# A change to a kernel

A Trainium2 kernel in Tile. Each change is traced through the code before it is run; then its result is given, and at the end why.

## The inputs

From the reference program:

~~~python
kernel_name = 'mk_decoder_preln_d2_seqx_r4_3b2358'
~~~

The reference program's inputs, by name, type and shape:

~~~text
x: float32 [16, 112, 512]
ctx_2048: float32 [16, 375, 512]
mask_BxSx4224_bf0: bool [16, 112, 1056]
L0_attn_weight_qkv: float32 [768, 512]
L0_attn_weight_proj: float32 [512, 512]
L0_xattn_ln_w: float32 [512]
L0_xattn_ln_b: float32 [512]
L0_xattn_wq: float32 [2048, 512]
L0_xattn_wq_scale: float32 []
L0_xattn_q_in_scale: float32 [512]
L0_xattn_wqx: float32 [2048, 512]
L0_xattn_wqx_scale: float32 []
L0_xattn_qx_in_scale: float32 [512]
L0_xattn_wk: float32 [1024, 512]
L0_xattn_wk_scale: float32 []
L0_xattn_k_in_scale: float32 [512]
L0_xattn_wv: float32 [1024, 512]
L0_xattn_wv_scale: float32 []
L0_xattn_v_in_scale: float32 [512]
L0_xattn_w_kv_x: float32 [2048, 512]
L0_xattn_qln_w: float32 [128]
L0_xattn_qln_b: float32 [128]
L0_xattn_kln_w: float32 [128]
L0_xattn_kln_b: float32 [128]
L0_xattn_qxln_w: float32 [128]
L0_xattn_qxln_b: float32 [128]
L0_xattn_kxln_w: float32 [128]
L0_xattn_kxln_b: float32 [128]
L0_xattn_wproj: float32 [512, 4096]
L0_xattn_proj_w_scale: float32 []
L0_xattn_proj_in_scale: float32 []
L0_xattn_proj_smooth: float32 [4096]
L0_ffn_gate_w: float32 [512, 8]
L0_ffn_w1: float32 [8, 512, 448]
L0_ffn_w2: float32 [8, 448, 512]
L0_ffn_w3: float32 [8, 512, 448]
L0_ffn_sw1: float32 [512, 448]
L0_ffn_sw2: float32 [448, 512]
L0_ffn_sw3: float32 [512, 448]
L0_ffn_expert_bias: float32 [8]
L1_attn_Wq: float32 [512, 512]
L1_attn_bq: float32 [512]
L1_attn_Wk: float32 [512, 512]
L1_attn_bk: float32 [512]
L1_attn_Wv: float32 [512, 512]
L1_attn_bv: float32 [512]
L1_attn_Wo: float32 [512, 512]
L1_attn_bo: float32 [512]
L1_xattn_wq: float32 [512, 512]
L1_xattn_wk: float32 [512, 512]
L1_xattn_wv: float32 [512, 512]
L1_xattn_wo: float32 [512, 512]
L1_ffn_W_up: float32 [2048, 512]
L1_ffn_W_gate: float32 [2048, 512]
L1_ffn_W_down: float32 [512, 2048]
~~~

## The kernel

This version passes the check below. Parts that the changes do not touch are left out, as marked.

~~~python
import math
from contextlib import ExitStack
import concourse.bass as bass
import concourse.tile as tile
from concourse import mybir
from concourse._compat import with_exitstack
from concourse.masks import make_identity
F32 = mybir.dt.float32
BF16 = mybir.dt.bfloat16
U16 = mybir.dt.uint16
AF = mybir.ActivationFunctionType
ALU = mybir.AluOpType
AX = mybir.AxisListType
PSUM = bass.MemoryType.PSUM
DRAM = bass.MemoryType.DRAM
P = 128
B, S, D = 16, 112, 512
SC = 375
CC = 125
NCH = 3
KC = D // P
GB = 4
NB = B // GB
NT = GB * S
E, HID = 8, 448
HC = 112
FQ = 4
SLOTS, SLOT = 4, 6144
NEG = -1.0e30
EPS = 1e-5
ROUND = 1.5 * 2.0**23
FP8_MAX = 448.0
V_LNW, V_LNB, V_INS, V_QLN, V_KLN, V_QXLN, V_KXLN, V_SMOOTH, V_BQ, V_BK, V_END = (
    0, 4, 8, 24, 26, 28, 30, 32, 64, 68, 72,
)
S_WQ, S_WK, S_WV, S_WQX, S_PIN, S_PW, S_END = 0, 1, 2, 3, 4, 5, 6
def bc(ap, shape):
    return ap.to_broadcast(shape)
class Ctx:
    pass
def chunks(slot, at, c, n, rows=P):
    return slot[:rows, at : at + c * n].rearrange("p (c n) -> p c n", c=c)
def row_stats(k, rows, t):
    nc, n = k.nc, len(rows)
    st = k.small.tile([t, n, 6], F32, tag="bn_st", name="bn_st")
    mv = k.small.tile([t, n, 2], F32, tag="bn_mv", name="bn_mv")
    rs = k.small.tile([t, n], F32, tag="bn_rs", name="bn_rs")
    for i, r in enumerate(rows):
        nc.vector.bn_stats(st[:, i, :], r)
        nc.vector.bn_aggr(mv[:, i, :], st[:, i, :])
    nc.scalar.activation(rs, mv[:, :, 1], AF.Sqrt, bias=k.eps[:t])
    nc.vector.reciprocal(rs, rs)
    return mv, rs
def normalize(k, dst, src, mv, rs, i):
    k.nc.vector.tensor_scalar(
        dst, src, mv[:, i, 0:1], rs[:, i : i + 1], ALU.subtract, ALU.mult
    )
def transposed(k, src, t):
    ps = k.psum.tile([P, KC, t], F32, tag="tr", name="ps_xt", bufs=2)
    for c in range(KC):
        k.nc.tensor.transpose(ps[:, c, :], src[:, c * P : (c + 1) * P], k.ident[:t, :t])
    return ps
def block_xt(k, wk, rows, t):
    nc = k.nc
    xt = wk.tile([P, KC, len(rows) * t], F32, tag="xt", name="xt", bufs=2)
    mv, rs = row_stats(k, rows, t)
    for i, r in enumerate(rows):
        xn = wk.tile([t, D], F32, tag="xn", name="xn", bufs=2)
        normalize(k, xn, r, mv, rs, i)
        nc.scalar.copy(xt[:, :, i * t : (i + 1) * t], transposed(k, xn, t))
    return xt
def softmax_rows(k, wk, ps, t, n, kk, scale, mask):
    nc = k.nc
    sc = wk.tile([t, n, kk], F32, tag="sm_s", name="sm_s", bufs=3)
    mx = k.small.tile([t, n], F32, tag="sm_m", name="sm_m")
    sm = k.small.tile([t, n], F32, tag="sm_d", name="sm_d")
# ... lines 77 to 80 left out
        src, scale = sc, 1.0
    else:
        src = ps
    nc.vector.tensor_reduce(mx, src, AX.X, ALU.max)
    nc.vector.tensor_tensor(sc, src, bc(mx.unsqueeze(2), [t, n, kk]), ALU.subtract)
    nc.scalar.activation(sc, sc, AF.Exp, scale=scale)
# ... lines 87 to 90 left out
def narrow_heads(k, wk, xt, t, ng, qw, q_evac, kw, k_evac, v_of, scale, mask):
    nc, n = k.nc, ng * t
    at = wk.tile([P, KC, GB * t], F32, tag="at", name="at", bufs=2)
    for g in range(KC):
        qp = k.psum.tile([P, 512], F32, tag="mm", name="ps_q", bufs=3)
# ... lines 96 to 99 left out
        qt = wk.tile([P, GB * t], F32, tag="qt", name="qt", bufs=2)
        q_evac(qt[:, :n], qp[:, :n], g)
        kp = k.psum.tile([P, 512], F32, tag="mm", name="ps_k", bufs=3)
# ... lines 103 to 113 left out
        for i in range(ng):
            tok = slice(i * t, (i + 1) * t)
            ps = k.psum.tile([t, 4, t], F32, tag="sc", name="ps_s", bufs=2)
            nc.tensor.matmul(ps, qt[:, tok], kd[:, :, tok], start=True, stop=True)
            pr = softmax_rows(k, wk, ps, t, 4, t, scale, mask)
            pt = k.psum.tile([t, 4, t], F32, tag="tr", name="ps_pt", bufs=2)
            for j in range(4):
                nc.tensor.transpose(pt[:, j, :], pr[:, j, :], k.ident[:t, :t])
            ptt = wk.tile([t, 4, t], F32, tag="ptt", name="ptt", bufs=2)
            nc.scalar.copy(ptt, pt)
            av = k.psum.tile([P, t], F32, tag="acc", name="ps_av", bufs=1)
# ... lines 125 to 131 left out
def out_rows(k, at, w, i, t, nk=KC):
    po = k.psum.tile([t, D], F32, tag="mm", name="ps_o", bufs=3)
    for c in range(nk):
        k.nc.tensor.matmul(
            po, at[:, c, i * t : (i + 1) * t], w[:, c, :], start=c == 0, stop=c == nk - 1
        )
    return po
def diagonals(k, pool, n):
    k.diag, k.n_diag = [], 0
    for i in range(2):
        kd = pool.tile([P, 4, n], F32, tag=f"kd{i}", name=f"kd{i}")
        k.nc.gpsimd.memset(kd, 0.0)
        k.diag.append(kd)
def stage_attn0(k):
    nc, slot = k.nc, k.slots["attn0", 0]
# ... lines 147 to 150 left out
    with k.tc.tile_pool(name="s1", bufs=1) as wk:
        mask = wk.tile([P, P], F32, tag="mask", name="mask")
# ... lines 153 to 162 left out
        diagonals(k, wk, GB * P)
        def keep(dst, src, *_):
            nc.scalar.copy(dst, src)
        def keep_k(dst, src, g, j):
            (nc.vector.tensor_copy if j % 2 else nc.scalar.copy)(dst, src)
        total = B * S // P
        rows = [k.x_rows[:, i, :] for i in range(total)]
        for i, row in enumerate(rows):
            nc.scalar.dma_start(out=row, in_=k.a["x_sb"][i * P : (i + 1) * P, :])
        for t0 in range(0, total, GB):
            ng = min(GB, total - t0)
            xt = block_xt(k, wk, rows[t0 : t0 + ng], P)
            vn = wk.tile([P, GB, P], F32, tag="vn", name="vn", bufs=2)
            for i in range(ng):
                pv = k.psum.tile([P, P], F32, tag="mm", name="ps_v", bufs=3)
# ... lines 178 to 198 left out
def load_residual(k):
    rows = k.x_dram.rearrange("(s b) d -> b s d", b=B)
    for b in range(B):
        k.nc.sync.dma_start(out=k.x[:, b, :], in_=rows[b])
def to_fp8(k, y, m, t):
    nc = k.nc
    nc.vector.tensor_scalar(y, y, FP8_MAX, -FP8_MAX, ALU.min, ALU.max)
    nc.vector.tensor_scalar(m.bitcast(U16), y.bitcast(U16), 0x7F80, None, ALU.bitwise_and)
    nc.vector.tensor_scalar(m, m, 2.0**-6, 1.5 * 2.0**20, ALU.max, ALU.mult)
    nc.vector.tensor_tensor(t, y, m, ALU.add)
    nc.vector.tensor_tensor(t, t, m, ALU.subtract)
def head_norm(k, wk, x, t, n):
    nc = k.nc
    mean = k.small.tile([t, n], F32, tag=f"hn_m{n}", name="hn_m")
    var = k.small.tile([t, n], F32, tag=f"hn_v{n}", name="hn_v")
    sq = wk.tile([t, n, P], F32, tag="sq", name="sq", bufs=1)
# ... lines 215 to 221 left out
    nc.gpsimd.tensor_tensor(x, x, bc(var.unsqueeze(2), [t, n, P]), ALU.mult)
def scaled_shift(k, dst, src, at):
    k.nc.scalar.activation(
        dst, src, AF.Identity, bias=k.vec[:, at + 1 : at + 2], scale=k.vec[:, at : at + 1]
    )
def project_heads(k, wk, av, acc, wp, h0, first, last):
    nc = k.nc
    y = wk.tile([P, 4, S], BF16, tag="cat_y", name="cat_y", bufs=2)
    m = wk.tile([P, 4, S], BF16, tag="cat_m", name="cat_m", bufs=2)
    t = wk.tile([P, 4, S], F32, tag="cat_t", name="cat_t", bufs=2)
    nc.vector.tensor_tensor(
        y, av, bc(k.r_smooth[:, h0 : h0 + 4].unsqueeze(2), [P, 4, S]), ALU.mult
    )
    to_fp8(k, y, m, t)
    for h in range(4):
        nc.tensor.matmul(
            acc, t[:, h, :], wp[:, h, :], start=first and h == 0, stop=last and h == 3
        )
def add_scaled(k, b, acc):
    k.nc.vector.scalar_tensor_tensor(
        k.x[:, b, :], acc, k.c_proj[:S], k.x[:, b, :], ALU.mult, ALU.add
    )
def stage_fp8_self(k):
    nc = k.nc
    slots = [k.slots["self", q] for q in range(4)]
    with k.tc.tile_pool(name="s2a", bufs=1) as wk:
        for b in range(B):
            z = k.x[:, b, :]
            for i in range(2):
                mv, rs = row_stats(k, [z], S)
                xn = wk.tile([S, D], F32, tag=f"xn{i}", name=f"xn{i}", bufs=2)
# ... lines 253 to 255 left out
            ln = wk.tile([P, KC, S], F32, tag="ln", name="ln", bufs=2)
# ... lines 257 to 260 left out
            y = wk.tile(sh, BF16, tag="xq_y", name="xq_y")
            m = wk.tile(sh, BF16, tag="xq_m", name="xq_m")
            xq = wk.tile(sh, F32, tag="xq", name="xq", bufs=2)
# ... lines 264 to 268 left out
            acc = k.psum.tile([S, D], F32, tag="acc", name="ps_acc", bufs=1)
            for q in range(4):
# ... lines 271 to 274 left out
                qk = wk.tile([S, 6, P], F32, tag="qk", name="qk", bufs=2)
                v = wk.tile([S, 2, P], F32, tag="v", name="v", bufs=2)
                pq = k.psum.tile([S, 512], F32, tag="mm", name="ps_q", bufs=3)
# ... lines 278 to 283 left out
                pkv = k.psum.tile([S, 4, P], F32, tag="mm", name="ps_kv", bufs=3)
# ... lines 285 to 297 left out
                qt = wk.tile([P, 4, S], F32, tag="qt", name="qt", bufs=2)
                kt = wk.tile([P, 2, S], F32, tag="kt", name="kt", bufs=2)
                for dst, h0, n, at in ((qt, 0, 4, V_QLN), (kt, 4, 2, V_KLN)):
                    ps = k.psum.tile([P, n, S], F32, tag="tr", name="ps_t", bufs=2)
# ... lines 302 to 304 left out
                ps = k.psum.tile([S, 4, S], F32, tag="sc", name="ps_s", bufs=2)
# ... lines 306 to 310 left out
                pt = k.psum.tile([S, 4, S], F32, tag="tr", name="ps_pt", bufs=2)
                for h in range(4):
                    nc.tensor.transpose(pt[:, h, :], pr[:, h, :], k.ident[:S, :S])
                ptt = wk.tile([S, 4, S], F32, tag="ptt", name="ptt", bufs=2)
                nc.scalar.copy(ptt, pt)
                av = k.psum.tile([P, 4, S], F32, tag="mm", name="ps_av", bufs=3)
# ... lines 317 to 325 left out
def exp_rows(k, dst, src, scale, sums):
    nc, t = k.nc, dst.shape[0]
    mx = k.small.tile([t, 1], F32, tag="ex_m", name="ex_m", bufs=4)
    nc.vector.tensor_reduce(mx, src, AX.X, ALU.max)
    nc.vector.tensor_scalar(mx, mx, -scale, None, ALU.mult)
    nc.scalar.activation(dst, src, AF.Exp, bias=mx, scale=scale, accum_out=sums)
def stage_fp8_cross(k):
    nc = k.nc
    slots = [k.slots["cross", q] for q in range(4)]
    scale = 1.0 / math.sqrt(P)
    with k.tc.tile_pool(name="s2b", bufs=1) as wk:
        for b in range(B):
            xq = wk.tile([P, KC, S], F32, tag="xq", name="xq", bufs=2)
            nc.sync.dma_start(out=xq, in_=k.xqx_dram[b])
            ct = wk.tile([P, KC, SC], F32, tag="ct", name="ct", bufs=2)
            nc.sync.dma_start(out=ct, in_=k.a["ctx_t"][b])
            acc = k.psum.tile([S, D], F32, tag="acc", name="ps_acc", bufs=1)
            for q in range(4):
# ... lines 344 to 346 left out
                qn = wk.tile([S, 4, P], F32, tag="qn", name="qn", bufs=2)
                kn = wk.tile([CC, 2 * NCH, P], F32, tag="kn", name="kn", bufs=2)
                vn = wk.tile([CC, NCH, 2, P], F32, tag="vn", name="vn", bufs=2)
                pq = k.psum.tile([S, 512], F32, tag="mm", name="ps_q", bufs=3)
# ... lines 351 to 356 left out
                for ch in range(NCH):
                    pkv = k.psum.tile([CC, 4, P], F32, tag="mm", name="ps_kv", bufs=3)
# ... lines 359 to 367 left out
                qt = wk.tile([P, 4, S], F32, tag="qt", name="qt", bufs=2)
                ps = k.psum.tile([P, 4, S], F32, tag="tr", name="ps_t", bufs=2)
# ... lines 370 to 372 left out
                kt = wk.tile([P, 2, SC], F32, tag="kt", name="kt", bufs=2)
                for g in range(2):
                    ps = k.psum.tile([P, NCH, CC], F32, tag="tr", name="ps_t", bufs=2)
# ... lines 376 to 380 left out
                sums = k.small.tile([S, 4], F32, tag="cx_s", name="cx_s")
                heads = []
                for h in range(4):
                    ps = k.psum.tile([S, SC], F32, tag="sc", name="ps_s", bufs=2)
                    nc.tensor.matmul(ps, qt[:, h, :], kt[:, h // 2, :], start=True, stop=True)
                    pr = wk.tile([S, SC], F32, tag="pr", name="pr", bufs=6)
                    exp_rows(k, pr, ps, scale, sums[:, h : h + 1])
                    heads.append(pr)
                nc.vector.reciprocal(sums, sums)
                for h in range(4):
                    nc.vector.tensor_scalar(
                        heads[h], heads[h], sums[:, h : h + 1], None, ALU.mult
                    )
                ptt = wk.tile([CC, NCH, 4, S], F32, tag="ptt", name="ptt", bufs=1)
                for ch in range(NCH):
                    pt = k.psum.tile([CC, 4, S], F32, tag="tr", name="ps_pt", bufs=2)
                    for h in range(4):
                        nc.tensor.transpose(
                            pt[:, h, :], heads[h][:, ch * CC : (ch + 1) * CC], k.ident[:S, :S]
                        )
                    nc.scalar.copy(ptt[:, ch], pt)
                av = k.psum.tile([P, 4, S], F32, tag="mm", name="ps_av", bufs=3)
                for g in range(2):
                    for ch in range(NCH):
# ... lines 405 to 408 left out
                        )
                project_heads(k, wk, av, acc, wp, 16 + 4 * q, q == 0, q == 3)
                if b == B - 1:
                    load_next(k)
            add_scaled(k, b, acc)
def gates(k, wk, xts, gt):
    nc = k.nc
    gw = wk.tile([P, KC, E], F32, tag="gw", name="gw")
    nc.sync.dma_start(out=gw, in_=k.a["L0_ffn_gate_w"].rearrange("(c p) e -> p c e", p=P))
    bias = wk.tile([S, E], F32, tag="gbias", name="gbias")
    nc.sync.dma_start(out=bias, in_=k.a["gate_bias"].partition_broadcast(S))
    sh = [S, B, E]
    new = lambda n: wk.tile(sh, F32, tag=n, name=n)
    one = lambda n: wk.tile([S, B], F32, tag=n, name=n)
    io, s, bs, eq, c, sel = (new(f"g_{n}") for n in ("io", "s", "bs", "eq", "c", "sel"))
    m, d = one("g_m"), one("g_d")
    nc.gpsimd.iota(
        io, pattern=[[0, B], [1, E]], base=0, channel_multiplier=0,
        allow_small_or_imprecise_dtypes=True,
    )
    ps = k.psum.tile(sh, F32, tag="acc", name="ps_g", bufs=1)
    for b in range(B):
        for c4 in range(KC):
            nc.tensor.matmul(
                ps[:, b, :], xts[:, c4, b * S : (b + 1) * S], gw[:, c4, :],
                start=c4 == 0, stop=c4 == KC - 1,
            )
    wide = lambda v: bc(v.unsqueeze(2), sh)
    nc.vector.tensor_reduce(m, ps, AX.X, ALU.max)
    nc.vector.tensor_tensor(s, ps, wide(m), ALU.subtract)
    nc.scalar.activation(s, s, AF.Exp)
    nc.vector.tensor_reduce(d, s, AX.X, ALU.add)
    nc.vector.reciprocal(d, d)
    nc.vector.tensor_tensor(s, s, wide(d), ALU.mult)
    nc.vector.tensor_tensor(bs, s, bc(bias.unsqueeze(1), sh), ALU.add)
    for i in range(2):
        nc.vector.tensor_reduce(m, bs, AX.X, ALU.max)
        nc.vector.tensor_tensor(eq, bs, wide(m), ALU.is_equal)
        nc.vector.scalar_tensor_tensor(c, eq, -64.0, io, ALU.mult, ALU.add)
        nc.vector.tensor_reduce(d, c, AX.X, ALU.min)
        nc.vector.tensor_tensor(eq, c, wide(d), ALU.is_equal)
        if i == 0:
            nc.vector.tensor_copy(sel, eq)
            nc.vector.scalar_tensor_tensor(bs, eq, NEG, bs, ALU.mult, ALU.add)
        else:
            nc.vector.tensor_tensor(sel, sel, eq, ALU.add)
    nc.vector.tensor_tensor(s, s, sel, ALU.mult)
    for g in range(NB):
        pt = k.psum.tile([E, NT], F32, tag="tr", name="ps_gt", bufs=2)
        for i in range(GB):
            nc.tensor.transpose(
                pt[:, i * S : (i + 1) * S], s[:, g * GB + i, :], k.ident[:S, :S]
            )
        nc.vector.tensor_copy(gt[:, g * NT : (g + 1) * NT], pt)
def stage_moe(k):
    nc = k.nc
    with k.tc.tile_pool(name="s3", bufs=1) as wk:
        xt = wk.tile([P, KC, B * S], F32, tag="xts", name="xts")
        for g in range(NB):
            rows = [k.x[:, g * GB + i, :] for i in range(GB)]
            mv, rs = row_stats(k, rows, S)
            for i in range(GB):
                b = g * GB + i
                xn = wk.tile([S, D], F32, tag="xn", name="xn", bufs=2)
                normalize(k, xn, rows[i], mv, rs, i)
                nc.scalar.copy(xt[:, :, b * S : (b + 1) * S], transposed(k, xn, S))
        pick = wk.tile([E, E, P], F32, tag="pick", name="pick")
        nc.gpsimd.memset(pick, 1.0)
        nc.gpsimd.affine_select(
            out=pick, in_=pick, pattern=[[-1, E], [0, P]], compare_op=ALU.is_equal, fill=0.0,
            base=0, channel_multiplier=1,
        )
        gt = wk.tile([E, B * S], F32, tag="gt", name="gt")
        for e in range(-1, E):
            slot = k.slots["expert", e]
            if e == 0:
                gates(k, wk, xt, gt)
            w1 = chunks(slot, 0, KC, HID)
            w3 = chunks(slot, KC * HID, KC, HID)
            w2 = chunks(slot, 2 * KC * HID, 4, D, HC)
            for g in range(NB):
                tok = slice(g * NT, (g + 1) * NT)
                xs = xt[:, :, tok]
                if e >= 0:
                    pg = k.psum.tile([P, NT], F32, tag="acc", name="ps_pg", bufs=1)
                    nc.tensor.matmul(pg, pick[:, e, :], gt[:, tok], start=True, stop=True)
                    xs = wk.tile([P, KC, NT], F32, tag="xs", name="xs", bufs=2)
                    nc.vector.tensor_tensor(
                        xs, xt[:, :, tok], bc(pg.unsqueeze(1), [P, KC, NT]), ALU.mult
                    )
                h = wk.tile([HC, 4, NT], F32, tag="h", name="h", bufs=2)
                for f in range(4):
                    cols = slice(f * HC, (f + 1) * HC)
                    p1 = k.psum.tile([HC, NT], F32, tag="sc", name="ps_1", bufs=2)
                    p3 = k.psum.tile([HC, NT], F32, tag="tr", name="ps_3", bufs=2)
                    for pp, w in ((p1, w1), (p3, w3)):
                        for c in range(KC):
                            nc.tensor.matmul(
                                pp, w[:, c, cols], xs[:, c, :], start=c == 0, stop=c == 3
                            )
                    sl = wk.tile([HC, NT], F32, tag="xn", name="sl", bufs=2)
                    nc.scalar.activation(sl, p1, AF.Silu)
                    nc.vector.tensor_tensor(h[:, f, :], sl, p3, ALU.mult)
                for i in range(GB):
                    b = g * GB + i
                    po = out_rows(k, h, w2, i, S, 4)
                    nc.vector.tensor_tensor(k.x[:, b, :], k.x[:, b, :], po, ALU.add)
            load_next(k)
def stage_attn1(k):
    nc = k.nc
    wq, wkk = (chunks(k.slots["attn1", 0], 2048 * i, KC, D) for i in range(2))
    wv, wo = (chunks(k.slots["attn1", 1], 2048 * i, KC, D) for i in range(2))
    root = 1.0 / math.sqrt(math.sqrt(32.0))
    with k.tc.tile_pool(name="s4", bufs=1) as wk:
        mask = wk.tile([S, S], F32, tag="mask", name="mask")
        nc.gpsimd.memset(mask, 0.0)
        nc.gpsimd.affine_select(
            out=mask, in_=mask, pattern=[[-1, S]], compare_op=ALU.is_ge, fill=NEG,
            base=0, channel_multiplier=1,
        )
        rows = wk.tile([S, 2, D], F32, tag="rows", name="rows")
        nc.sync.dma_start(out=rows, in_=k.a["attn1_rows"].partition_broadcast(S))
        diagonals(k, wk, NT)
        def q_evac(dst, src, g):
            nc.vector.tensor_scalar(
                dst, src, k.vec[:, V_BQ + g : V_BQ + g + 1], root, ALU.add, ALU.mult
            )
        def k_evac(dst, src, g, j):
            bias = k.vec[32 * j : 32 * j + 32, V_BK + g : V_BK + g + 1]
            nc.vector.tensor_scalar(dst, src, bias, root, ALU.add, ALU.mult)
        for g in range(NB):
            xt = block_xt(k, wk, [k.x[:, g * GB + i, :] for i in range(GB)], S)
            vn = wk.tile([S, GB, D], F32, tag="vn", name="vn")
            for i in range(GB):
                pv = out_rows(k, xt, wv, i, S)
                nc.vector.tensor_tensor(vn[:, i, :], pv, rows[:, 0, :], ALU.add)
            at = narrow_heads(
                k, wk, xt, S, GB,
                lambda c, h: wq[:, c, h * P : (h + 1) * P], q_evac,
                lambda c, h: wkk[:, c, h * P : (h + 1) * P], k_evac,
                lambda i, h, j: vn[:, i, h * P + 32 * j : h * P + 32 * j + 32],
                1.0, mask,
            )
            for i in range(GB):
                b = g * GB + i
                po = out_rows(k, at, wo, i, S)
                ob = wk.tile([S, D], F32, tag="ob", name="ob", bufs=2)
                nc.vector.tensor_tensor(ob, po, rows[:, 1, :], ALU.add)
                nc.gpsimd.tensor_tensor(k.x[:, b, :], k.x[:, b, :], ob, ALU.add)
    load_next(k)
    load_next(k)
def stage_cross1(k):
# ... lines 561 to 563 left out
    scale = 1.0 / math.sqrt(D)
    with k.tc.tile_pool(name="s5", bufs=1) as wk:
        for g in range(NB):
            xt = block_xt(k, wk, [k.x[:, g * GB + i, :] for i in range(GB)], S)
            qt = wk.tile([P, KC, NT], F32, tag="qt", name="qt")
            kt = wk.tile([P, KC, NT], F32, tag="kt", name="kt")
            for n, (dst, w) in enumerate(((qt, wq), (kt, wkk))):
                for f in range(KC):
                    pp = k.psum.tile([P, NT], F32, tag="mm", name="ps_p", bufs=3)
# ... lines 573 to 580 left out
            for i in range(GB):
                b = g * GB + i
                tok = slice(i * S, (i + 1) * S)
                ct = wk.tile([P, KC, SC], F32, tag="ct", name="ct", bufs=2)
                nc.sync.dma_start(out=ct, in_=k.a["ctx_t"][b])
                cn = wk.tile([CC, NCH, D], F32, tag="cn", name="cn", bufs=2)
# ... lines 587 to 589 left out
                vn = wk.tile([S, D], F32, tag="vn", name="vn", bufs=2)
                nc.scalar.copy(vn, out_rows(k, xt, wv, i, S))
                ps = k.psum.tile([S, SC + S], F32, tag="sc", name="ps_s", bufs=2)
# ... lines 593 to 600 left out
                pr = wk.tile([S, SC + S], F32, tag="pr", name="pr", bufs=2)
                sums = k.small.tile([S, 1], F32, tag="c1_s", name="c1_s")
# ... lines 603 to 605 left out
                pt = k.psum.tile([CC, 4, S], F32, tag="tr", name="ps_pt", bufs=2)
# ... lines 607 to 611 left out
                ptt = wk.tile([CC, 4, S], F32, tag="ptt", name="ptt", bufs=2)
                nc.scalar.copy(ptt[:, :NCH, :], pt[:, :NCH, :])
                nc.vector.tensor_copy(ptt[:S, NCH, :], pt[:S, NCH, :])
                av = k.psum.tile([P, KC, S], F32, tag="acc", name="ps_av", bufs=1)
# ... lines 616 to 624 left out
                at = wk.tile([P, KC, S], F32, tag="at", name="at", bufs=2)
# ... lines 626 to 629 left out
def stage_ffn(k):
    nc = k.nc
    slots = [k.slots["ffn", q] for q in range(FQ)]
    with k.tc.tile_pool(name="s6", bufs=1) as wk:
        sums = wk.tile([P, 3, FQ], F32, tag="sums", name="sums")
# ... lines 635 to 639 left out
        tot = wk.tile([P, 3], F32, tag="tot", name="tot")
        nc.vector.tensor_reduce(tot, sums, AX.X, ALU.add)
        ones = wk.tile([P, P], F32, tag="ones", name="ones")
        nc.gpsimd.memset(ones, 1.0)
        pt = k.psum.tile([P, 3], F32, tag="acc", name="ps_tot", bufs=1)
        nc.tensor.matmul(pt, ones, tot, start=True, stop=True)
        sc = wk.tile([P, 3], F32, tag="scale", name="scale")
        rc = wk.tile([P, 3], F32, tag="rscale", name="rscale")
        nc.vector.tensor_scalar(sc, pt, 1.0 / (4 * D * D), 1e-8, ALU.mult, ALU.add)
        nc.vector.reciprocal(rc, sc)
        def ternary(q, m):
            w = slots[q][:, 2048 * m : 2048 * (m + 1)]
            t = wk.tile([P, 2048], F32, tag="tern", name="tern", bufs=2)
            nc.vector.tensor_scalar(t, w, rc[:, m : m + 1], ROUND, ALU.mult, ALU.add)
            nc.vector.tensor_scalar(t, t, ROUND, 1.0, ALU.subtract, ALU.min)
            nc.vector.tensor_scalar(t, t, -1.0, sc[:, m : m + 1], ALU.max, ALU.mult)
            nc.gpsimd.tensor_tensor(t, t, w, ALU.subtract)
            nc.gpsimd.tensor_tensor(w, w, t, ALU.add)
        for g in range(NB):
            xt = block_xt(k, wk, [k.x[:, g * GB + i, :] for i in range(GB)], S)
            hs = []
            for q in range(FQ):
# ... lines 662 to 666 left out
                h = wk.tile([P, 4, NT], F32, tag="h", name="h", bufs=5)
                for f in range(4):
                    cols = slice(f * P, (f + 1) * P)
                    pu = k.psum.tile([P, NT], F32, tag="sc", name="ps_u", bufs=2)
                    pg = k.psum.tile([P, NT], F32, tag="tr", name="ps_g", bufs=2)
                    for pp, w in ((pu, wu), (pg, wg)):
                        for c in range(KC):
                            nc.tensor.matmul(
                                pp, w[:, c, cols], xt[:, c, :], start=c == 0, stop=c == 3
                            )
                    sl = wk.tile([P, NT], F32, tag="sl", name="sl", bufs=2)
                    nc.scalar.activation(sl, pu, AF.Silu)
                    nc.vector.tensor_tensor(h[:, f, :], sl, pg, ALU.mult)
                hs.append(h)
            if g == 0:
                for q in range(FQ):
                    ternary(q, 2)
            for i in range(GB):
                b = g * GB + i
                po = k.psum.tile([S, D], F32, tag="mm", name="ps_o", bufs=3)
                for q in range(FQ):
                    wd = chunks(slots[q], 4096, 4, D)
                    for f in range(4):
                        nc.tensor.matmul(
                            po, hs[q][:, f, i * S : (i + 1) * S], wd[:, f, :],
                            start=q == 0 and f == 0, stop=q == FQ - 1 and f == 3,
                        )
                xo = wk.tile([S, D], F32, tag="xo", name="xo", bufs=2)
                nc.vector.tensor_tensor(xo, po, k.x[:, b, :], ALU.add)
                nc.sync.dma_start(out=k.out[b], in_=xo)
def load_next(k):
    if not k.loads:
        return
    what, i = k.loads.pop(0)
    if what == "expert":
        pre, at = ("L0_ffn_w", i) if i >= 0 else ("L0_ffn_sw", slice(None))
        w1, w2, w3 = (k.a[f"{pre}{n}"][at] for n in (1, 2, 3))
        parts = [
            w1.rearrange("(c p) n -> p c n", p=P),
            w3.rearrange("(c p) n -> p c n", p=P),
            w2.rearrange("(c p) n -> p c n", p=HC),
        ]
    else:
        w = k.a[f"{what}_w"][i]
        n = w.shape[-1]
        parts = [w[:, at : min(at + 2048, n)] for at in range(0, n, 2048)]
    slot = k.wpool.tile([P, SLOT], F32, tag="slot", name=f"w_{what}", bufs=SLOTS)
    at = 0
    for src in parts:
        rows, n = src.shape[0], src.free_size()
        dst = slot[:rows, at : at + n]
        if len(src.shape) == 3:
            dst = dst.rearrange("p (c n) -> p c n", c=src.shape[1])
        k.nc.sync.dma_start(out=dst, in_=src)
        at += n
    k.slots[what, i] = slot
LOADS = (
    [("attn0", 0)]
    + [("self", q) for q in range(4)]
    + [("cross", q) for q in range(4)]
    + [("expert", e) for e in range(-1, E)]
    + [(what, i) for what in ("attn1", "cross1") for i in range(2)]
    + [("ffn", q) for q in range(FQ)]
)
STAGES = (
# ... lines 732 to 735 left out
def program(ctx: ExitStack, tc: tile.TileContext, a, out):
    nc = tc.nc
    k = Ctx()
    k.tc, k.nc, k.a, k.out, k.slots, k.loads = tc, nc, a, out, {}, list(LOADS)
    const = ctx.enter_context(tc.tile_pool(name="const", bufs=1))
    k.wpool = ctx.enter_context(tc.tile_pool(name="weights", bufs=1))
    k.small = ctx.enter_context(tc.tile_pool(name="small", bufs=3))
    k.psum = ctx.enter_context(tc.tile_pool(name="psum", bufs=1, space=PSUM))
    dram = ctx.enter_context(tc.tile_pool(name="dram", bufs=1, space=DRAM))
    k.x_dram = dram.tile([B * S, D], F32, tag="x_dram", name="x_dram")
    k.xqx_dram = dram.tile([B, P, KC, S], F32, tag="xqx_dram", name="xqx_dram")
    k.ident = const.tile([P, P], F32, tag="ident", name="ident")
    make_identity(nc, k.ident)
    k.eps = const.tile([P, 1], F32, tag="eps", name="eps")
    nc.gpsimd.memset(k.eps, EPS)
    k.vec = const.tile([P, V_END], F32, tag="vec", name="vec")
    nc.scalar.dma_start(out=k.vec, in_=a["vecs"])
    k.scal = const.tile([P, S_END], F32, tag="scal", name="scal")
    nc.scalar.dma_start(out=k.scal, in_=a["scalars"].partition_broadcast(P))
    k.r_ins = const.tile([P, 16], F32, tag="r_ins", name="r_ins")
    nc.vector.reciprocal(k.r_ins, k.vec[:, V_INS : V_INS + 16])
    k.r_smooth = const.tile([P, 32], F32, tag="r_smooth", name="r_smooth")
    nc.vector.reciprocal(k.r_smooth, k.vec[:, V_SMOOTH : V_SMOOTH + 32])
    k.c_proj = const.tile([P, 1], F32, tag="c_proj", name="c_proj")
    nc.vector.tensor_tensor(
        k.c_proj, k.scal[:, S_PIN : S_PIN + 1], k.scal[:, S_PW : S_PW + 1], ALU.mult
    )
    k.x_rows = const.tile([P, B, D], F32, tag="x", name="x")
    k.x = k.x_rows[:S]
    for _ in range(SLOTS):
        load_next(k)
    for stage in STAGES:
        stage(k)
def laid_out(i):
    import numpy as np
    c = np.ascontiguousarray
    def kxm(w):
        n, kk = w.shape
        return w.T.reshape(kk // P, P, n).transpose(1, 0, 2)
    def pack(*parts):
        return np.concatenate([w.reshape(P, -1) for w in parts], axis=1)
    qkv = i["L0_attn_weight_qkv"].reshape(4, 192, D)
    q0, k0, v0 = (qkv[:, lo:hi].reshape(-1, D) for lo, hi in ((0, 128), (128, 160), (160, 192)))
    wkv, wproj = i["L0_xattn_w_kv_x"], i["L0_xattn_wproj"]
    up, gate, down = (i[f"L1_ffn_W_{n}"] for n in ("up", "gate", "down"))
    def four(w, q):
        n = w.shape[0] // 4
        return w[n * q : n * (q + 1)]
    def self_w(q):
        return pack(
            kxm(four(i["L0_xattn_wq"], q)), kxm(four(i["L0_xattn_wk"], q)),
            kxm(four(i["L0_xattn_wv"], q)), kxm(wproj[:, 512 * q : 512 * (q + 1)]),
        )
    def cross_w(q):
        kv = np.concatenate([four(wkv[:1024], q), four(wkv[1024:], q)])
        at = 2048 + 512 * q
        return pack(kxm(four(i["L0_xattn_wqx"], q)), kxm(kv), kxm(wproj[:, at : at + 512]))
    def ffn_w(q):
        return pack(kxm(four(up, q)), kxm(four(gate, q)), kxm(down[:, 512 * q : 512 * (q + 1)]))
    cols = [i["L0_xattn_ln_w"], i["L0_xattn_ln_b"]]
    cols += [i[f"L0_xattn_{n}_in_scale"] for n in ("q", "k", "v", "qx")]
    cols += [i[f"L0_xattn_{n}ln_{x}"] for n in ("q", "k", "qx", "kx") for x in "wb"]
    cols += [i["L0_xattn_proj_smooth"], i["L1_attn_bq"], i["L1_attn_bk"]]
    scalars = ("wq_scale", "wk_scale", "wv_scale", "wqx_scale", "proj_in_scale", "proj_w_scale")
    got = {
        "x_sb": i["x"].transpose(1, 0, 2).reshape(B * S, D),
        "ctx_2048": i["ctx_2048"],
        "ctx_t": i["ctx_2048"].transpose(0, 2, 1).reshape(B, KC, P, SC).transpose(0, 2, 1, 3),
        "attn0_w": pack(kxm(q0), kxm(k0), kxm(v0), kxm(i["L0_attn_weight_proj"]))[None],
        "self_w": np.stack([self_w(q) for q in range(4)]),
        "cross_w": np.stack([cross_w(q) for q in range(4)]),
        "ffn_w": np.stack([ffn_w(q) for q in range(FQ)]),
        "vecs": np.concatenate([v.reshape(-1, P).T for v in cols], axis=1),
        "scalars": np.stack([i[f"L0_xattn_{n}"].reshape(()) for n in scalars])[None],
        "gate_bias": i["L0_ffn_expert_bias"][None],
        "attn1_rows": np.stack([i["L1_attn_bv"], i["L1_attn_bo"]])[None],
    }
    for what, names in (("attn1", "Wq Wk Wv Wo"), ("cross1", "wq wk wv wo")):
        w = [kxm(i[f"L1_{what.replace('cross', 'xattn')[:-1]}_{n}"]) for n in names.split()]
        got[f"{what}_w"] = np.stack([pack(*w[:2]), pack(*w[2:])])
    for n in ("gate_w", "w1", "w2", "w3", "sw1", "sw2", "sw3"):
        got[f"L0_ffn_{n}"] = i[f"L0_ffn_{n}"]
    return {n: c(v) for n, v in got.items()}
def kernel(**inputs):
    import numpy as np
    import concourse.bacc as bacc
    from concourse.bass_utils import run_bass_kernel_spmd
    arrays = laid_out({n: np.asarray(v) for n, v in inputs.items()})
    nc = bacc.Bacc("TRN2", target_bir_lowering=False, num_devices=1)
    a = {
        n: nc.dram_tensor(f"in_{n}", v.shape, mybir.dt.from_np(v.dtype), kind="ExternalInput").ap()
        for n, v in arrays.items()
    }
    out = nc.dram_tensor("out", (B, S, D), F32, kind="ExternalOutput").ap()
    with tile.TileContext(nc) as tc:
        program(tc, a, out)
    r = run_bass_kernel_spmd(nc, [{f"in_{n}": v for n, v in arrays.items()}], core_ids=[0])
    return r.results[0]["out"]
~~~

## The check

Each version is built for the chip and then run in the instruction-level simulator with its race detector on. The run must end, and the outputs must be finite and agree with the reference within bounds. A version can fail by a data race, a semaphore race, a deadlock, NaN or inf, wrong values, a read of memory that it has not written, or a refusal by the build. The simulator fills memory that was never written with NaN and refuses most reads of bytes that still belong to an earlier tile. Tile gives a tile its slot at its first write; tiles of one tag take their slots in the order in which the code first writes them, while other ready work may be reordered; a deadlock over slots is found when the kernel is built.

## Change 1, to the kernel above

~~~diff
--- before.py
+++ after.py
@@ -8,6 +8,7 @@
 F32 = mybir.dt.float32
 BF16 = mybir.dt.bfloat16
 U16 = mybir.dt.uint16
+I32 = mybir.dt.int32
 AF = mybir.ActivationFunctionType
 ALU = mybir.AluOpType
 AX = mybir.AxisListType
@@ -24,6 +25,8 @@
 NT = GB * S
 E, HID = 8, 448
 HC = 112
+MW = 2 * KC * HID + 4 * D
+MT = (2 * B * S + E * (P - 1)) // P
 FQ = 4
 SLOTS, SLOT = 4, 6144
 NEG = -1.0e30
@@ -411,7 +414,7 @@
                 if b == B - 1:
                     load_next(k)
             add_scaled(k, b, acc)
-def gates(k, wk, xts, gt):
+def gates(k, wk, xts):
     nc = k.nc
     gw = wk.tile([P, KC, E], F32, tag="gw", name="gw")
     nc.sync.dma_start(out=gw, in_=k.a["L0_ffn_gate_w"].rearrange("(c p) e -> p c e", p=P))
@@ -420,7 +423,7 @@
     sh = [S, B, E]
     new = lambda n: wk.tile(sh, F32, tag=n, name=n)
     one = lambda n: wk.tile([S, B], F32, tag=n, name=n)
-    io, s, bs, eq, c, sel = (new(f"g_{n}") for n in ("io", "s", "bs", "eq", "c", "sel"))
+    io, s, bs, c = (new(f"g_{n}") for n in ("io", "s", "bs", "c"))
     m, d = one("g_m"), one("g_d")
     nc.gpsimd.iota(
         io, pattern=[[0, B], [1, E]], base=0, channel_multiplier=0,
@@ -441,25 +444,187 @@
     nc.vector.reciprocal(d, d)
     nc.vector.tensor_tensor(s, s, wide(d), ALU.mult)
     nc.vector.tensor_tensor(bs, s, bc(bias.unsqueeze(1), sh), ALU.add)
+    hot, gate = [], []
     for i in range(2):
         nc.vector.tensor_reduce(m, bs, AX.X, ALU.max)
-        nc.vector.tensor_tensor(eq, bs, wide(m), ALU.is_equal)
-        nc.vector.scalar_tensor_tensor(c, eq, -64.0, io, ALU.mult, ALU.add)
+        nc.vector.tensor_tensor(c, bs, wide(m), ALU.is_equal)
+        nc.vector.scalar_tensor_tensor(c, c, -64.0, io, ALU.mult, ALU.add)
         nc.vector.tensor_reduce(d, c, AX.X, ALU.min)
+        eq, g = new(f"g_eq{i}"), one(f"g_g{i}")
         nc.vector.tensor_tensor(eq, c, wide(d), ALU.is_equal)
         if i == 0:
-            nc.vector.tensor_copy(sel, eq)
             nc.vector.scalar_tensor_tensor(bs, eq, NEG, bs, ALU.mult, ALU.add)
-        else:
-            nc.vector.tensor_tensor(sel, sel, eq, ALU.add)
-    nc.vector.tensor_tensor(s, s, sel, ALU.mult)
-    for g in range(NB):
-        pt = k.psum.tile([E, NT], F32, tag="tr", name="ps_gt", bufs=2)
-        for i in range(GB):
-            nc.tensor.transpose(
-                pt[:, i * S : (i + 1) * S], s[:, g * GB + i, :], k.ident[:S, :S]
-            )
-        nc.vector.tensor_copy(gt[:, g * NT : (g + 1) * NT], pt)
+        nc.vector.tensor_tensor(c, s, eq, ALU.mult)
+        nc.vector.tensor_reduce(g, c, AX.X, ALU.add)
+        hot.append(eq)
+        gate.append(g)
+    return hot, gate
+def prefix(k, wk, x, n, tag):
+    step, i = 1, 0
+    while step < n:
+        y = wk.tile(list(x.shape), F32, tag=f"{tag}{i % 2}", name=tag)
+        k.nc.vector.tensor_copy(y[:, :step], x[:, :step])
+        k.nc.vector.tensor_tensor(y[:, step:], x[:, step:], x[:, : n - step], ALU.add)
+        x, step, i = y, 2 * step, i + 1
+    return x
+def routes(k, wk, hot, gate):
+    nc = k.nc
+    sh = [S, B, E]
+    new = lambda n, shape, dt=F32: wk.tile(shape, dt, tag=n, name=n)
+    sel = new("g_c", sh)
+    nc.vector.tensor_tensor(sel, hot[0], hot[1], ALU.add)
+    lower, ones = new("lower", [S, S]), new("ones", [S, S])
+    nc.gpsimd.memset(ones, 1.0)
+    nc.gpsimd.affine_select(
+        out=lower, in_=ones, pattern=[[1, S]], compare_op=ALU.is_gt, fill=0.0,
+        base=0, channel_multiplier=-1,
+    )
+    within = k.psum.tile(sh, F32, tag="acc", name="ps_w", bufs=1)
+    nc.tensor.matmul(within, lower, sel, start=True, stop=True)
+    rank = new("g_s", sh)
+    nc.vector.tensor_copy(rank, within)
+    per_b = k.psum.tile(sh, F32, tag="acc", name="ps_b", bufs=1)
+    nc.tensor.matmul(per_b, ones, sel, start=True, stop=True)
+    tot = new("g_tot", sh)
+    nc.vector.tensor_copy(tot, per_b)
+    cum = prefix(k, wk, tot, B, "g_cum")
+    nc.vector.tensor_tensor(rank[:, 1:], rank[:, 1:], cum[:, : B - 1], ALU.add)
+    steps = new("g_st", [S, B])
+    nc.gpsimd.iota(
+        steps, pattern=[[P, B]], base=0, channel_multiplier=0, allow_small_or_imprecise_dtypes=True
+    )
+    over = new("g_over", [S, E, B])
+    nc.vector.tensor_tensor(
+        over, bc(cum[:, B - 1].unsqueeze(2), [S, E, B]), bc(steps.unsqueeze(1), [S, E, B]),
+        ALU.is_gt,
+    )
+    nt = new("g_nt", [S, E])
+    nc.vector.tensor_reduce(nt, over, AX.X, ALU.add)
+    end = prefix(k, wk, nt, E, "g_end")
+    first = new("g_first", [S, E])
+    nc.vector.tensor_tensor(first, end, nt, ALU.subtract)
+    tiles = new("g_ti", [S, MT])
+    nc.gpsimd.iota(
+        tiles, pattern=[[1, MT]], base=0, channel_multiplier=0, allow_small_or_imprecise_dtypes=True
+    )
+    past = new("g_past", [1, MT, E])
+    nc.vector.tensor_tensor(
+        past, bc(tiles[:1].unsqueeze(2), [1, MT, E]), bc(end[:1].unsqueeze(1), [1, MT, E]), ALU.is_ge
+    )
+    exp_f, exp_i = new("g_ef", [1, MT]), new("g_ei", [1, MT], I32)
+    nc.vector.tensor_reduce(exp_f, past, AX.X, ALU.add)
+    nc.vector.tensor_scalar(exp_i, exp_f, E - 1.0, None, ALU.min)
+    lane = new("g_lane", [S, P])
+    nc.gpsimd.iota(
+        lane, pattern=[[1, P]], base=0, channel_multiplier=0, allow_small_or_imprecise_dtypes=True
+    )
+    token = new("g_tok", [S, B])
+    nc.gpsimd.iota(
+        token, pattern=[[S, B]], base=0, channel_multiplier=1, allow_small_or_imprecise_dtypes=True
+    )
+    tab = k.psum.tile([P, 2, MT], F32, tag="acc", name="ps_tab", bufs=1)
+    slots = []
+    for i in range(2):
+        r, f, t, pos = (new(f"g_{n}{i}", [S, B]) for n in "rftp")
+        w = new("g_bs", sh)
+        nc.vector.tensor_tensor(w, hot[i], rank, ALU.mult)
+        nc.vector.tensor_reduce(r, w, AX.X, ALU.add)
+        nc.vector.tensor_tensor(w, hot[i], bc(first.unsqueeze(1), sh), ALU.mult)
+        nc.vector.tensor_reduce(f, w, AX.X, ALU.add)
+        nc.vector.tensor_scalar(t, r, -63.5, 1.0 / P, ALU.add, ALU.mult)
+        nc.vector.tensor_scalar(t, t, ROUND, ROUND, ALU.add, ALU.subtract)
+        nc.vector.scalar_tensor_tensor(pos, t, -float(P), r, ALU.mult, ALU.add)
+        nc.vector.tensor_tensor(t, t, f, ALU.add)
+        slot = new(f"g_slot{i}", [S, B], I32)
+        nc.vector.scalar_tensor_tensor(slot, t, float(P), pos, ALU.mult, ALU.add)
+        slots.append(slot)
+        what = new(f"g_what", [S, B, 2, MT])
+        at = what[:, :, 0, :]
+        nc.vector.tensor_tensor(
+            at, bc(t.unsqueeze(2), [S, B, MT]), bc(tiles.unsqueeze(1), [S, B, MT]), ALU.is_equal
+        )
+        for n, v in ((1, gate[i]), (0, token)):
+            nc.vector.tensor_tensor(
+                what[:, :, n, :], at, bc(v.unsqueeze(2), [S, B, MT]), ALU.mult
+            )
+        for g in range(NB):
+            place = wk.tile([S, GB, P], F32, tag="place", name="place", bufs=2)
+            nc.vector.tensor_tensor(
+                place, bc(pos[:, g * GB : (g + 1) * GB].unsqueeze(2), [S, GB, P]),
+                bc(lane.unsqueeze(1), [S, GB, P]), ALU.is_equal,
+            )
+            for j in range(GB):
+                b = g * GB + j
+                nc.tensor.matmul(
+                    tab, place[:, j, :], what[:, b], start=i == 0 and b == 0,
+                    stop=i == 1 and b == B - 1,
+                )
+    idx, weight = new("g_idx", [P, MT], I32), new("g_w", [P, MT])
+    nc.vector.tensor_copy(idx, tab[:, 0, :])
+    nc.vector.tensor_copy(weight, tab[:, 1, :])
+    return idx, weight, slots, exp_i
+def gather(k, dst, src, idx):
+    k.nc.gpsimd.indirect_dma_start(
+        out=dst, out_offset=None, in_=src, in_offset=bass.IndirectOffsetOnAxis(ap=idx, axis=0)
+    )
+def moe_weights(slot):
+    return (
+        chunks(slot, 0, KC, HID), chunks(slot, KC * HID, KC, HID),
+        chunks(slot, 2 * KC * HID, 4, D, HC),
+    )
+def shared_expert(k, wk, xt, g):
+    nc = k.nc
+    w1, w3, w2 = moe_weights(k.slots["shared", 0])
+    tok = slice(g * NT, (g + 1) * NT)
+    hs = []
+    for f in range(4):
+        cols = slice(f * HC, (f + 1) * HC)
+        p1 = k.psum.tile([HC, NT], F32, tag="sc", name="ps_1", bufs=2)
+        p3 = k.psum.tile([HC, NT], F32, tag="mm", name="ps_3", bufs=3)
+        for pp, w in ((p1, w1), (p3, w3)):
+            for c in range(KC):
+                nc.tensor.matmul(pp, w[:, c, cols], xt[:, c, tok], start=c == 0, stop=c == 3)
+        sl = wk.tile([P, NT], F32, tag="sl", name="sl", bufs=2)
+        h = wk.tile([P, NT], F32, tag="h", name="h", bufs=6)
+        nc.scalar.activation(sl[:HC], p1, AF.Silu)
+        nc.vector.tensor_tensor(h[:HC], sl[:HC], p3, ALU.mult)
+        hs.append(h)
+    for i in range(GB):
+        b = g * GB + i
+        po = k.psum.tile([S, D], F32, tag="mm", name="ps_o", bufs=3)
+        for f in range(4):
+            nc.tensor.matmul(
+                po, hs[f][:HC, i * S : (i + 1) * S], w2[:, f, :], start=f == 0, stop=f == 3
+            )
+        nc.vector.tensor_tensor(k.x[:, b, :], k.x[:, b, :], po, ALU.add)
+def expert_tile(k, wk, j, slot, idx, weight):
+    nc = k.nc
+    w1, w3, w2 = moe_weights(slot)
+    xg = wk.tile([P, D], F32, tag="row", name="xg", bufs=6)
+    gather(k, xg, k.xn_dram, idx[:, j : j + 1])
+    xt = wk.tile([P, KC, P], F32, tag="xgt", name="xgt", bufs=2)
+    nc.scalar.copy(xt, transposed(k, xg, P))
+    p1 = k.psum.tile([P, HID], F32, tag="sc", name="ps_1", bufs=2)
+    p3 = k.psum.tile([P, HID], F32, tag="mm", name="ps_3", bufs=3)
+    for pp, w in ((p1, w1), (p3, w3)):
+        for c in range(KC):
+            nc.tensor.matmul(pp, xt[:, c, :], w[:, c, :], start=c == 0, stop=c == 3)
+    gate = weight[:, j : j + 1]
+    sl = wk.tile([P, HID], F32, tag="sl", name="sl", bufs=2)
+    h = wk.tile([P, HID], F32, tag="h", name="h", bufs=6)
+    nc.scalar.activation(sl, p1, AF.Silu, scale=gate)
+    nc.vector.scalar_tensor_tensor(h, p3, gate, sl, ALU.mult, ALU.mult)
+    ps = k.psum.tile([HC, 4, P], F32, tag="tr", name="ps_ht", bufs=2)
+    for f in range(4):
+        nc.tensor.transpose(ps[:, f, :], h[:, f * HC : (f + 1) * HC], k.ident)
+    ht = wk.tile([HC, 4, P], F32, tag="ht", name="ht", bufs=2)
+    nc.vector.tensor_copy(ht, ps)
+    po = k.psum.tile([P, D], F32, tag="mm", name="ps_y", bufs=3)
+    for f in range(4):
+        nc.tensor.matmul(po, ht[:, f, :], w2[:, f, :], start=f == 0, stop=f == 3)
+    y = wk.tile([P, D], F32, tag="row", name="y", bufs=6)
+    nc.scalar.copy(y, po)
+    nc.scalar.dma_start(out=k.y_dram[j * P : (j + 1) * P, :], in_=y)
 def stage_moe(k):
     nc = k.nc
     with k.tc.tile_pool(name="s3", bufs=1) as wk:
@@ -469,51 +634,31 @@
             mv, rs = row_stats(k, rows, S)
             for i in range(GB):
                 b = g * GB + i
-                xn = wk.tile([S, D], F32, tag="xn", name="xn", bufs=2)
+                xn = wk.tile([P, D], F32, tag="row", name="xn", bufs=6)[:S]
                 normalize(k, xn, rows[i], mv, rs, i)
+                nc.scalar.dma_start(out=k.xn_dram[b * S : (b + 1) * S, :], in_=xn)
                 nc.scalar.copy(xt[:, :, b * S : (b + 1) * S], transposed(k, xn, S))
-        pick = wk.tile([E, E, P], F32, tag="pick", name="pick")
-        nc.gpsimd.memset(pick, 1.0)
-        nc.gpsimd.affine_select(
-            out=pick, in_=pick, pattern=[[-1, E], [0, P]], compare_op=ALU.is_equal, fill=0.0,
-            base=0, channel_multiplier=1,
-        )
-        gt = wk.tile([E, B * S], F32, tag="gt", name="gt")
-        for e in range(-1, E):
-            slot = k.slots["expert", e]
-            if e == 0:
-                gates(k, wk, xt, gt)
-            w1 = chunks(slot, 0, KC, HID)
-            w3 = chunks(slot, KC * HID, KC, HID)
-            w2 = chunks(slot, 2 * KC * HID, 4, D, HC)
-            for g in range(NB):
-                tok = slice(g * NT, (g + 1) * NT)
-                xs = xt[:, :, tok]
-                if e >= 0:
-                    pg = k.psum.tile([P, NT], F32, tag="acc", name="ps_pg", bufs=1)
-                    nc.tensor.matmul(pg, pick[:, e, :], gt[:, tok], start=True, stop=True)
-                    xs = wk.tile([P, KC, NT], F32, tag="xs", name="xs", bufs=2)
-                    nc.vector.tensor_tensor(
-                        xs, xt[:, :, tok], bc(pg.unsqueeze(1), [P, KC, NT]), ALU.mult
-                    )
-                h = wk.tile([HC, 4, NT], F32, tag="h", name="h", bufs=2)
-                for f in range(4):
-                    cols = slice(f * HC, (f + 1) * HC)
-                    p1 = k.psum.tile([HC, NT], F32, tag="sc", name="ps_1", bufs=2)
-                    p3 = k.psum.tile([HC, NT], F32, tag="tr", name="ps_3", bufs=2)
-                    for pp, w in ((p1, w1), (p3, w3)):
-                        for c in range(KC):
-                            nc.tensor.matmul(
-                                pp, w[:, c, cols], xs[:, c, :], start=c == 0, stop=c == 3
-                            )
-                    sl = wk.tile([HC, NT], F32, tag="xn", name="sl", bufs=2)
-                    nc.scalar.activation(sl, p1, AF.Silu)
-                    nc.vector.tensor_tensor(h[:, f, :], sl, p3, ALU.mult)
-                for i in range(GB):
-                    b = g * GB + i
-                    po = out_rows(k, h, w2, i, S, 4)
-                    nc.vector.tensor_tensor(k.x[:, b, :], k.x[:, b, :], po, ALU.add)
+        hot, gate = gates(k, wk, xt)
+        idx, weight, slots, expert = routes(k, wk, hot, gate)
+        for g in range(NB // 2):
+            shared_expert(k, wk, xt, g)
+        for j in range(MT):
+            e = nc.sync.value_load(expert[:, j : j + 1], min_val=0, max_val=E - 1)
+            slot = k.wpool.tile([P, SLOT], F32, tag="slot", name="w_expert", bufs=SLOTS)
+            nc.sync.dma_start(
+                out=slot[:, : MW], in_=k.a["moe_w"][bass.ds(e, 1)].rearrange("o p n -> (o p) n")
+            )
+            expert_tile(k, wk, j, slot, idx, weight)
+        for g in range(NB // 2, NB):
+            shared_expert(k, wk, xt, g)
+        for _ in range(3):
             load_next(k)
+        for b in range(B):
+            for slot in slots:
+                y = wk.tile([P, D], F32, tag="row", name="yg", bufs=6)[:S]
+                gather(k, y, k.y_dram, slot[:, b : b + 1])
+                nc.vector.tensor_tensor(k.x[:, b, :], k.x[:, b, :], y, ALU.add)
+        load_next(k)
 def stage_attn1(k):
     nc = k.nc
     wq, wkk = (chunks(k.slots["attn1", 0], 2048 * i, KC, D) for i in range(2))
@@ -698,33 +843,21 @@
     if not k.loads:
         return
     what, i = k.loads.pop(0)
-    if what == "expert":
-        pre, at = ("L0_ffn_w", i) if i >= 0 else ("L0_ffn_sw", slice(None))
-        w1, w2, w3 = (k.a[f"{pre}{n}"][at] for n in (1, 2, 3))
-        parts = [
-            w1.rearrange("(c p) n -> p c n", p=P),
-            w3.rearrange("(c p) n -> p c n", p=P),
-            w2.rearrange("(c p) n -> p c n", p=HC),
-        ]
-    else:
-        w = k.a[f"{what}_w"][i]
-        n = w.shape[-1]
-        parts = [w[:, at : min(at + 2048, n)] for at in range(0, n, 2048)]
+    w = k.a[f"{what}_w"][i]
+    n = w.shape[-1]
+    parts = [w[:, at : min(at + 2048, n)] for at in range(0, n, 2048)]
     slot = k.wpool.tile([P, SLOT], F32, tag="slot", name=f"w_{what}", bufs=SLOTS)
     at = 0
     for src in parts:
-        rows, n = src.shape[0], src.free_size()
-        dst = slot[:rows, at : at + n]
-        if len(src.shape) == 3:
-            dst = dst.rearrange("p (c n) -> p c n", c=src.shape[1])
-        k.nc.sync.dma_start(out=dst, in_=src)
+        n = src.shape[1]
+        k.nc.sync.dma_start(out=slot[:, at : at + n], in_=src)
         at += n
     k.slots[what, i] = slot
 LOADS = (
     [("attn0", 0)]
     + [("self", q) for q in range(4)]
     + [("cross", q) for q in range(4)]
-    + [("expert", e) for e in range(-1, E)]
+    + [("shared", 0)]
     + [(what, i) for what in ("attn1", "cross1") for i in range(2)]
     + [("ffn", q) for q in range(FQ)]
 )
@@ -743,6 +876,8 @@
     k.psum = ctx.enter_context(tc.tile_pool(name="psum", bufs=1, space=PSUM))
     dram = ctx.enter_context(tc.tile_pool(name="dram", bufs=1, space=DRAM))
     k.x_dram = dram.tile([B * S, D], F32, tag="x_dram", name="x_dram")
+    k.xn_dram = dram.tile([B * S, D], F32, tag="xn_dram", name="xn_dram")
+    k.y_dram = dram.tile([MT * P, D], F32, tag="y_dram", name="y_dram")
     k.xqx_dram = dram.tile([B, P, KC, S], F32, tag="xqx_dram", name="xqx_dram")
     k.ident = const.tile([P, P], F32, tag="ident", name="ident")
     make_identity(nc, k.ident)
@@ -813,8 +948,13 @@
     for what, names in (("attn1", "Wq Wk Wv Wo"), ("cross1", "wq wk wv wo")):
         w = [kxm(i[f"L1_{what.replace('cross', 'xattn')[:-1]}_{n}"]) for n in names.split()]
         got[f"{what}_w"] = np.stack([pack(*w[:2]), pack(*w[2:])])
-    for n in ("gate_w", "w1", "w2", "w3", "sw1", "sw2", "sw3"):
-        got[f"L0_ffn_{n}"] = i[f"L0_ffn_{n}"]
+    def expert_w(w1, w3, w2):
+        w2 = np.pad(w2.reshape(4, HC, D).transpose(1, 0, 2), ((0, P - HC), (0, 0), (0, 0)))
+        return pack(kxm(w1.T), kxm(w3.T), w2)
+    w1, w2, w3, sw1, sw2, sw3 = (i[f"L0_ffn_{n}"] for n in ("w1", "w2", "w3", "sw1", "sw2", "sw3"))
+    got["L0_ffn_gate_w"] = i["L0_ffn_gate_w"]
+    got["shared_w"] = expert_w(sw1, sw3, sw2)[None]
+    got["moe_w"] = np.stack([expert_w(w1[e], w3[e], w2[e]) for e in range(E)])
     return {n: c(v) for n, v in got.items()}
 def kernel(**inputs):
     import numpy as np
~~~

### Trace

1. The diff, hunk by hunk.
- Constants: `I32`; `MW = 2*4*448 + 4*512 = 5632`; `MT = (3584 + 1016)//128 = 35`.
- `gates`: no `gt`; returns two one-hot tiles `g_eq0`, `g_eq1` and gate values `g_g0`, `g_g1`.
- New `prefix`, `routes`: small SBUF tags, three uses of PSUM tag "acc" (bufs 1), int32 index tiles.
- New `gather`: an indirect DMA on gpsimd.
- New `shared_expert`, `expert_tile`: PSUM tags "sc", "mm", "tr"; SBUF tags "row", "xgt", "sl", "h", "ht"; DRAM `xn_dram`, `y_dram`.
- `stage_moe`: two shared groups, 35 expert tiles each taking tag "slot", two shared groups, three loads, 32 gathers, one load.
- `load_next`: one branch only, full 128 rows.
- `LOADS`: nine expert entries become one `("shared", 0)`.
- `program`: two DRAM tiles. `laid_out`: `shared_w`, `moe_w`.

2. Routing values. `lower` comes from `pattern=[[1, S]]`, `channel_multiplier=-1`, `is_gt`: it is 1 where column > partition, so lhsT.T @ sel sums earlier partitions. `cum[:, :15]` is added to `rank[:, 1:]`. This gives a unique rank per expert. For rank 0, (0-63.5)/128 = -0.496 rounds to 0; for 127, 0.496 rounds to 0; for 128, 0.504 rounds to 1. `pos` is then 0..127. `steps` holds 0,128,...,1920, and an expert has at most 1792 tokens, so 16 steps cover its tile count. The sum of the ceilings is at most 35 because it is bounded by floor(4600/128). The routing closes.

3. `prefix` rotates two tags. For n=16 the steps 1,2,4,8 write cum0, cum1, cum0, cum1. The third write needs the first cum0 free, and its last reader is the second step. That closes, as does n=8 with end0, end1, end0. `first` then reads end0.

4. PSUM "acc": `within` is copied to `rank` before `per_b` is written; `per_b` is copied to `tot`; then `tab` is 2*35*4 = 280 bytes, inside one bank. Its 32 matmuls use one start at i=0,b=0 and one stop at i=1,b=15. The Trainium skill's PSUM page says a first_mm clears bits over the whole bank and quadrants; only one start is issued here, so the 280 bytes accumulate. Does the `tab` group miss part of its index? `what` is written for both n=1 and n=0; n=1 reads `at` before n=0 overwrites it in place. Closed.

5. Unassigned lanes give index 0 and weight 0. `gather` then reads row 0, which is finite; Silu(0)=0 and h=0. All 35*128 rows of `y_dram` are written by the loop, and `slots` stay within them. `xn_dram` has all 1792 rows written from 16*112. Both are Tile DRAM tiles, so the dependency through them is tracked. No unwritten read is found here.

6. Operands. `value_load` on sync reads int32 `exp_i`, capped at 7 by `min`. VectorE products with PSUM inputs take one PSUM tensor each: `h` uses `p3` from PSUM and `sl` from SBUF. The transposes read h in 112-column slices, 128 rows, identity 128. gpsimd touches no PSUM. `w2` is read on rows 0..111 of the slot, and the pad fills the rest. These close.

7. Space in s3, since growth is large. The main items are xts 28672, row 6*2048 = 12288, what 4480, place 4096, sl 3584, h 6*1792 = 10752, xgt 4096 and ht 4096. Smaller gate and route tiles come to about 9760. The sum is 81824. Outside: x 32768, weights 98304, other constants about 1088, and small about 1568 with `head_norm` partly left out. The total is about 215552 bytes. 208 KiB is 212992, so the total is some 2.5 KiB above the figure that the Trainium skill's SBUF page gives as approximately usable. The exact builder limit is not printed. This stays an open risk, not a settled refusal.

8. Weight slots: which tiles hold the four "slot" buffers when the expert loop starts? `program` issues four loads: attn0, self0, self1, self2. `stage_fp8_self` looks up self0..3 at its head, so a fifth load has happened by then. `stage_fp8_cross` looks up cross0..3 at its head, so at least nine loads are done. Its printed lines
`if b == B - 1:` / `load_next(k)` sit inside `for q in range(4)`, hence four more, at least thirteen. In the new `LOADS`, entries 10 to 13 are shared, attn1 0, attn1 1, cross1 0. Previously they were expert -1, 0, 1, 2, the first weights that the stage consumed.

9. First expert trip, j=0: `slot = k.wpool.tile([P, SLOT], F32, tag="slot", name="w_expert", bufs=SLOTS)` followed by its DMA needs a free slot. The cross weights are finished, but their four slots belong to shared, attn1 0, attn1 1 and cross1 0 by code order of first writes.
- attn1 0 and 1 are read in `stage_attn1`, after `stage_moe`, and read `k.x` values that wait on the gathers from `y_dram`, which wait on the experts.
- cross1 0 is read later still.
- shared is read by `shared_expert` for g=0,1 before the loop and for g=2,3 after it.

10. Could the later shared groups run early and free shared? Their `p1` uses PSUM tag "sc". The expert's `p1` of j=0 is the earlier tile of that tag, so it must get its first write first. That write is a matmul on `w1` from the w_expert slot. Thus w_expert 0 waits for the release of shared; the release waits for shared group 2; group 2 waits for the "sc" first writes of all 35 expert tiles; the first of those waits for w_expert 0. The circle is closed. Even with shared freed early, only one slot would circulate.

11. The remaining places. After the loop, three loads would be cross1 1, ffn 0, ffn 1, and the final one ffn 2. Under the intended count (only shared loaded on entry) they would be attn1 0, attn1 1, cross1 0 and cross1 1. The mismatch confirms that the stage expects three free slots which the unchanged cross stage fills. It would also block ffn 0 until `stage_attn1` frees a slot. "row" with six buffers has short uses: each xn, xg, y and yg is consumed in its own trip, so no cycle arises there.

12. Ranking. The slot cycle holds on every schedule and is found when the kernel is built. The space excess of step 7 could be met earlier if the limit is exactly 208 KiB, but that limit is approximate and part of the sum is unseen. Values and races show no fault. The forecast is a deadlock: the first w_expert slot waits for shared, whose last readers stand behind the experts.

Verdict before the run: it deadlocks (chance of passing: 3 in 100).

### Result

The version was refused by the build.

~~~text
ValueError: Not enough space for pool "s3" with 79.90625 kb per partition, max_allocated=0 in MemoryType.SB. There was 77.4375 kb per partition left
  Pool allocated at kernel.py:630
  line 971, in kernel: program(tc, a, out)
~~~

## Trying a fix

Step 7 found it: its 81824 bytes are the message's 79.90625 kb for "s3"; 77.4375 kb remain, so 2528 bytes must go. "place" is finished before "xgt" begins, both 2048 bytes times two: sharing loses no buffer. Steps 8 to 10's slot cycle needs one cross-stage load.

~~~diff
--- before.py
+++ after.py
@@ -412,5 +412,5 @@
                         )
                 project_heads(k, wk, av, acc, wp, 16 + 4 * q, q == 0, q == 3)
-                if b == B - 1:
+                if b == B - 1 and q == 0:
                     load_next(k)
             add_scaled(k, b, acc)
@@ -549,5 +549,5 @@
             )
         for g in range(NB):
-            place = wk.tile([S, GB, P], F32, tag="place", name="place", bufs=2)
+            place = wk.tile([S, GB, P], F32, tag="xgt", name="place", bufs=2)
             nc.vector.tensor_tensor(
                 place, bc(pos[:, g * GB : (g + 1) * GB].unsqueeze(2), [S, GB, P]),
~~~

Sharing saves 4096 bytes: "s3" takes 75.90625 kb of 77.4375. With one load in the cross stage only shared is held on entry, so experts rotate through three slots. Ten loads before `stage_moe`, four in it, two in `stage_attn1` and likely two left-out ones make the 18 entries of `LOADS`. The remaining risks are the left-out load counts, the register-addressed weight DMA, the indirect DMAs and the ROUND pair inside one instruction. Chance of passing: 80 in 100.

The patched version passed the check.

The run confirms that "s3" fits and that the whole patched version builds and passes; it was not run on a chip. The patch cures the fault for the check. Sharing "xgt" keeps two buffers of each tile. The load hunk takes three loads out of the cross stage, so `attn1` 0, `attn1` 1 and `cross1` 0 are loaded in `stage_moe` after the experts. No run tested it alone, so its need rests on the argument of steps 8 to 10. The printed lines give at least ten loads before `stage_moe`; that there are exactly ten, and the two in `stage_cross1`, rest on left-out lines.

## Why change 1 failed

The deciding rule is the builder's: all tiles of pool "s3", each tag times its `bufs`, must fit in what the other pools open at the same time leave per partition. Before the change the printed shapes of "s3" came to about 76064 bytes, which fit. The change drops "xs", "pick" and `gt` and shrinks "h" from 14336 to 10752 bytes, but adds more in "row", `what`, "place", "sl", "xgt", "ht" and the small route tiles.

On a chip. The build refuses this version, so no program exists and nothing reaches a chip.

The trace in hindsight. Step 7 reached the right pool and an exact sum. It then closed on "This stays an open risk, not a settled refusal", and step 12 ranked that below the slot cycle because "that limit is approximate". If the limit is about 212,800, less 79296 it leaves about 133,500 for the other pools, where the trace took 133728: about 200 bytes off, against an excess of 2528. The printed tile shapes and the 224 minus 16 KiB of the Trainium skill's SBUF page made the refusal the likelier first failure.

The cycle of steps 8 to 10 was shown by no run. The failing version stopped at the space, and the patched version changed the cross-stage loads together with the space. Whether the failing version would deadlock once it fits was not run.

To carry over. When a change rewrites the tiles of a large pool, add every tag times its `bufs` in bytes and compare with 208 KiB less the other pools that are open at the same time. An excess of a few KiB on a complete sum is to be ranked as the forecast, ahead of a slot cycle that also needs the build to get that far.
